# A change to a kernel

A Trainium2 kernel in raw Bass. Each change is traced through the code before it is run; then its result is given, and at the end why.

## The inputs

The reference program's inputs, by name, type and shape:

~~~text
x: float32 [16, 128, 256]
ctx_2048: float32 [16, 128, 256]
mask_BxS2_bk0: bool [16, 128]
L0_attn_W_attn: float32 [256, 768]
L0_attn_b_attn: float32 [768]
L0_attn_W_proj: float32 [256, 256]
L0_attn_b_proj: float32 [256]
L0_ffn_gate_w: float32 [704, 256]
L0_ffn_up_w: float32 [704, 256]
L0_ffn_down_w: float32 [256, 704]
L0_ffn_gate_s: float32 [704]
L0_ffn_up_s: float32 [704]
L0_ffn_down_s: float32 [256]
L1_attn_w_qkv: float32 [768, 256]
L1_attn_b_qkv: float32 [768]
L1_attn_w_out: float32 [256, 256]
L1_attn_b_out: float32 [256]
L1_xattn_norm_w: float32 [256]
L1_xattn_wq: float32 [256, 256]
L1_xattn_wk: float32 [256, 256]
L1_xattn_wv: float32 [256, 256]
L1_xattn_wo: float32 [256, 256]
L1_xattn_wg: float32 [256, 256]
L1_ffn_weight: float32 [256, 256]
L1_ffn_lora_A: float32 [8, 16, 256]
L1_ffn_lora_B: float32 [8, 256, 16]
L1_ffn_router_w: float32 [8, 256]
~~~

## The kernel

This version passes the check below. Parts that the changes do not touch are left out, as marked.

~~~python
import numpy as np
import concourse.bass as bass
from concourse import mybir
from contextlib import ExitStack
f32, bf16, u8, u32 = mybir.dt.float32, mybir.dt.bfloat16, mybir.dt.uint8, mybir.dt.uint32
ACT = mybir.ActivationFunctionType
ALU = mybir.AluOpType
AX = mybir.AxisListType
B, T, D = 16, 128, 256
U = 4
NIT = B // U
KT = D // 128
H0, HX0, H1 = 32, 8, 16
INTER, FT = 704, 6
E, R = 8, 16
MW = D + E * R + E
NEG = -1e30
LN_EPS, RMS_EPS = 1e-5, 1e-6
SLOPE = 2.0 ** (-8.0 / H0)
SCALE0, SCALEX = float(8) ** -0.5, 0.25
HD0, HD1 = 8, 16
K0 = 9 * HD0
K1 = 6 * HD1
STAGES = ["ctxT", "l0_xT", "l0_qk", "l0_r", "l0_c", "l0_ld", "l0_S", "l0_mx", "l0_P", "l0_n", "l0_o", "l0_ln",
# ... lines 25 to 29 left out
def in_order():
    order = []
    for s in STAGES:
        if s in ("m_a", "m_b"):
            continue
        if s == "m_o":
            for u in range(0, U, 2):
                order += [(g, v) for g in ("m_a", "m_b", "m_o") for v in (u, u + 1)]
            continue
        order += [(s, u) for u in range(U)]
    return order
ORDER = in_order()
SLOTS = {"sc": 2, "pr": 2, "o": 2, "p": 3}
TAKES = {
# ... lines 44 to 49 left out
def first_use():
    at, total = {}, {}
    for ring, takes in TAKES.items():
        n = 0
        for stage, u in ORDER:
            at[ring, stage, u] = n
            n += takes.get(stage, 0)
        assert n % SLOTS[ring] == 0
        total[ring] = n
    return at, total
RING_AT, RING_TOTAL = first_use()
X_USE = {"l0": 1, "x0": 2, "f": 3, "l1": 4, "c": 5}
SPLIT_USE = {"l0": 1, "x0": 2, "l1": 3, "c": 4}
MAX_USE = {"l0": 1, "x0": 2, "c": 3}
NORM_USE = {"l0": 1, "x0": 2, "f": 3, "l1": 4, "c_rms": 5, "c": 6, "m": 7}
LOADS_UP_TO = {"l0": 5, "x0": 11, "l1": 17, "c": 23}
VEC_STEPS = 144
def decoder_kernel(nc, t, out):
    ctx = ExitStack()
    with ctx:
        def sb(name, shape, dt=f32):
            return ctx.enter_context(nc.sbuf_tensor(name, shape, dt))
        def sem(name):
            return ctx.enter_context(nc.semaphore(name))
        def per_u(name):
            return [sem(f"{name}{u}") for u in range(U)]
        w_qk0, w_v0, w_p0 = sb("w_qk0", [128, KT, 512]), sb("w_v0", [128, KT, D]), sb("w_p0", [128, KT, D])
        w_gu, w_dn = sb("w_gu", [128, KT, 2 * FT * 128]), sb("w_dn", [128, FT, D])
        w_qk1, w_v1, w_o1 = sb("w_qk1", [128, KT, 512]), sb("w_v1", [128, KT, D]), sb("w_o1", [128, KT, D])
        w_qkc, w_vgc, w_oc = sb("w_qkc", [128, KT, 512]), sb("w_vgc", [128, KT, 512]), sb("w_oc", [128, KT, D])
        w_m, w_b = sb("w_m", [128, KT, MW]), sb("w_b", [128, D])
        b_qk0, b_qk1 = sb("b_qk0", [128, 4]), sb("b_qk1", [128, 4])
        bc_v0, bc_p0, bc_v1, bc_o1 = (sb(n, [128, D]) for n in ("bc_v0", "bc_p0", "bc_v1", "bc_o1"))
        norm_w = sb("norm_w", [128, KT])
        ident, identb = sb("ident", [128, 128]), sb("identb", [128, 128], bf16)
        decay = sb("decay", [128, H1, 128])
        causal_kq, alibi_qk = sb("causal_kq", [128, 128], bf16), sb("alibi_qk", [128, 128], bf16)
        key_bias, iota8 = sb("key_bias", [128, 1]), sb("iota8", [128, E])
        ones8, ones16 = sb("ones8", [128, 4, 32]), sb("ones16", [128, 2, 32])
        ones_row, minus_half = sb("ones_row", [1, 128], bf16), sb("minus_half", [128, 1])
        xc = [sb(f"xc{u}", [128, 2 * D]) for u in range(U)]
        ct = [sb(f"ct{u}", [128, KT, 128]) for u in range(U)]
        xt = [sb(f"xt{u}", [128, KT, 128]) for u in range(U)]
        qf = [sb(f"qf{u}", [128, 512]) for u in range(U)]
        pt = [sb(f"pt{u}", [128, 3, 512], bf16) for u in range(U)]
        sq = [sb(f"sq{u}", [128, 4096], bf16) for u in range(U)]
        sk = [sb(f"sk{u}", [128, 4096], bf16) for u in range(U)]
        v0 = [sb(f"v0{u}", [128, H0, 32]) for u in range(U)]
        vb = [sb(f"vb{u}", [128, H1, 32]) for u in range(U)]
        yb = [sb(f"yb{u}", [128, D]) for u in range(U)]
        nm = [sb(f"nm{u}", [128, H0]) for u in range(U)]
        st = [sb(f"st{u}", [128, 40]) for u in range(U)]
        ix = [sb(f"ix{u}", [128, 8], u32) for u in range(U)]
        mk8 = [sb(f"mk8{u}", [128, 1], u8) for u in range(U)]
        mr8 = [sb(f"mr8{u}", [1, 128], u8) for u in range(U)]
        mk = [sb(f"mk{u}", [128, 1]) for u in range(U)]
        mr = [sb(f"mr{u}", [1, 128], bf16) for u in range(U)]
        pb = sb("pb", [128, SLOTS["p"], 1024])
        sc = ctx.enter_context(nc.psum_tensor("sc", [128, 2, 1024], f32))
        pr = ctx.enter_context(nc.psum_tensor("pr", [128, 2, 512], f32))
        ob = ctx.enter_context(nc.psum_tensor("ob", [128, 2, 512], f32))
        scratch = [nc.dram_tensor(f"scratch{u}", (2 * 3 * 128 * 256,), bf16, kind="Internal").ap() for u in range(U)]
        ring_full = {r: [sem(f"{r}_full{i}") for i in range(n)] for r, n in SLOTS.items()}
        ring_free = {r: [sem(f"{r}_free{i}") for i in range(n)] for r, n in SLOTS.items()}
        w_loaded, scales_loaded, w_scaled = sem("w_loaded"), sem("scales_loaded"), sem("w_scaled")
        pads_zero, ones_set, keys_ones = sem("pads_zero"), sem("ones_set"), sem("keys_ones")
        vec_held, sp_held = sem("vec_held"), sem("sp_held")
        in_loaded, out_stored = per_u("in_loaded"), per_u("out_stored")
        x_ready, xn_ready = per_u("x_ready"), per_u("xn_ready")
        pa_ready, r_ready = per_u("pa_ready"), per_u("r_ready")
        pb_ready, parts_ready = per_u("pb_ready"), per_u("parts_ready")
        parts_stored, stack_loaded = per_u("parts_stored"), per_u("stack_loaded")
        ct_ready = per_u("ct_ready")
        mh_ready, max_loaded = per_u("mh_ready"), per_u("max_loaded")
        var_ready, rstd_ready, xb_ready = per_u("var_ready"), per_u("rstd_ready"), per_u("xb_ready")
        tanh_ready, mask_ready = per_u("tanh_ready"), per_u("mask_ready")
        gap_ready, egap_ready, axw_ready, axt_ready = per_u("gap_ready"), per_u("egap_ready"), per_u("axw_ready"), per_u("axt_ready")
        expert_ready, o_ready, vec_step = per_u("expert_ready"), per_u("o_ready"), sem("vec_step")
        weights = [(w_qk0, "w_qk0"), (w_v0, "w_v0"), (w_p0, "w_p0"), (w_gu, "w_gu"), (w_dn, "w_dn"), (w_qk1, "w_qk1"),
                   (w_v1, "w_v1"), (w_o1, "w_o1"), (w_qkc, "w_qkc"), (w_vgc, "w_vgc"), (w_oc, "w_oc"), (w_m, "w_m")]
        plain = [(w_b, "w_b"), (b_qk0, "b_qk0"), (b_qk1, "b_qk1"), (ident, "ident"), (identb, "identb"), (decay, "decay"),
                 (causal_kq, "causal_kq"), (alibi_qk, "alibi_qk"), (key_bias, "key_bias"), (iota8, "iota8"),
                 (ones8, "ones8"), (ones16, "ones16"), (norm_w, "norm_w")]
        spread = [(bc_v0, "b_v0"), (bc_p0, "b_p0"), (bc_v1, "b_v1"), (bc_o1, "b_o1")]
        N_SCALED = 2 + 4 * KT + FT + 1 + 2 * KT
        N_W = 16 * (len(weights) + len(plain) + len(spread))
        bc_gs, bc_us, bc_ds = pb[:, 0, 0:FT * 128], pb[:, 1, 0:FT * 128], pb[:, 2, 0:D]
        def ffn_space(u):
            return qf[u][:, :], pt[u][:, :, :].rearrange("p a n -> p (a n)").bitcast(f32)[:, 0:D]
        def on_all(name, n):
            return bass.AP(t[name].tensor, 0, [[0, 128], [1, n]])
        def flat(tensor, u_offset, *dims):
            return bass.AP(tensor, u_offset, [list(d) for d in dims])
        def pads(tensor, blocks, per, width):
            return bass.AP(tensor, 0, [[blocks * per * 32, 128], [per * 32, blocks], [32 + width, per], [1, width]])
        def at_slot(ring, stage, u, k=0):
            n = RING_AT[ring, stage, u] + k
            return n % SLOTS[ring], n // SLOTS[ring]
        def wait_full(eng, it, ring, stage, u, k=0):
            slot, before = at_slot(ring, stage, u, k)
            eng.wait_ge(ring_full[ring][slot], it * (RING_TOTAL[ring] // SLOTS[ring]) + (before + 1))
            return slot
        def wait_free(eng, it, ring, stage, u, k=0):
            slot, before = at_slot(ring, stage, u, k)
            eng.wait_ge(ring_free[ring][slot], it * (RING_TOTAL[ring] // SLOTS[ring]) + (before + 1))
            return slot
        def wait_attended(eng, it, stage, u):
            p, before = at_slot("p", stage, u, TAKES["p"][stage] - 1)
            eng.wait_ge(ring_free["p"][p], it * (RING_TOTAL["p"] // SLOTS["p"]) + (before + 2))
            return at_slot("o", stage, u)[0]
        def wait_use(eng, it, semaphore, use, per_iteration, step=1):
            eng.wait_ge(semaphore, it * (per_iteration * step) + use * step)
        block = ctx.enter_context(nc.Block())
        @block.sync
        def _(sp):
            sp.dma_start(bc_gs[:, 0:INTER], on_all("gate_s", INTER)).then_inc(scales_loaded, 16)
            sp.dma_start(bc_us[:, 0:INTER], on_all("up_s", INTER)).then_inc(scales_loaded, 16)
            sp.dma_start(bc_ds, on_all("down_s", D)).then_inc(scales_loaded, 16)
            for dst, name in weights:
                sp.dma_start(dst[:, :, :], t[name].rearrange("(k p) n -> p k n", p=128)).then_inc(w_loaded, 16)
            for dst, name in plain:
                dims = "p a b -> p (a b)"
                d = dst[:, :, :].rearrange(dims) if len(dst.shape) == 3 else dst[:, :]
                s = t[name].rearrange(dims) if len(dst.shape) == 3 else t[name]
                sp.dma_start(d, s).then_inc(w_loaded, 16)
            for dst, name in spread:
                sp.dma_start(dst[:, :], on_all(name, D)).then_inc(w_loaded, 16)
            def store_parts(it, u, layer, hd):
                wait_use(sp, it, parts_ready[u], SPLIT_USE[layer], 4)
                row = 128 // hd * 256
                for c in range(3):
                    for side in range(2):
                        dst = flat(scratch[u].tensor, (3 * side + c) * hd * row, (256, 128 // hd), (row, hd), (1, 256))
                        sp.dma_start(dst, pt[u][:, c, 256 * side:256 * side + 256]).then_inc(parts_stored[u], 16)
            def load_stacks(it, u, layer):
                wait_use(sp, it, parts_stored[u], SPLIT_USE[layer], 4, 96)
                dram = scratch[u].tensor
                if layer == "l0":
                    row, keys = 4096, 3 * 8 * 4096
                    for c in range(3):
                        sp.dma_start(sq[u][24 * c:24 * c + 24, :], flat(dram, c * 8 * row, (0, 3), (row, 8), (1, row)))\
                          .then_inc(stack_loaded[u], 16)
                    sp.dma_start(sk[u][0:72, :], flat(dram, keys, (0, 3), (row, 24), (1, row))).then_inc(stack_loaded[u], 16)
                    sp.dma_start(sk[u][72:74, :], t["ones2"]).then_inc(stack_loaded[u], 16)
                    return
                row, part, keys = 2048, 16 * 2048, 3 * 16 * 2048
                for first, n, c in ((0, 3, 0), (48, 2, 1), (80, 1, 2)):
                    sp.dma_start(sq[u][first:first + 16 * n, 0:2048], flat(dram, c * part, (0, n), (row, 16), (1, row)))\
                      .then_inc(stack_loaded[u], 16)
                    sp.dma_start(sk[u][first:first + 16 * n, 0:2048], flat(dram, keys, (row, 16 * n), (1, row)))\
                      .then_inc(stack_loaded[u], 16)
            def load_max(it, u, layer, rows, first):
                slot, before = at_slot("pr", f"{layer}_mx", u)
                sp.wait_ge(ring_free["pr"][slot], it * (RING_TOTAL["pr"] // 2) + (before + 2))
                for j in range(2):
                    sp.dma_start(sq[u][first + j:first + j + 1, 0:rows * 128], pt[u][0:rows, j, 0:128])\
                      .then_inc(max_loaded[u], 16)
            with sp.Fori(0, NIT) as it:
                for u in range(U):
                    b = it * U + u
                    sp.dma_start(xc[u][:, 0:D], t["x"][b]).then_inc(in_loaded[u], 16)
                    sp.dma_start(xc[u][:, D:2 * D], t["ctx"][b]).then_inc(in_loaded[u], 16)
                    sp.dma_start(mk8[u][:, :], t["mask_col"][b]).then_inc(in_loaded[u], 16)
                    sp.dma_start(mr8[u][:, :], t["mask_row"][b]).then_inc(in_loaded[u], 16)
                for stage, u in ORDER:
                    if stage == "l0_c":
                        store_parts(it, u, "l0", HD0)
                    elif stage in ("x0_c", "l1_c", "c_c"):
                        store_parts(it, u, stage[:-2], HD1)
                    elif stage in ("l0_ld", "x0_ld", "l1_ld", "c_ld"):
                        load_stacks(it, u, stage[:-3])
                    elif stage == "l0_mx":
                        load_max(it, u, "l0", H0, K0)
                    elif stage in ("x0_mx", "c_mx"):
                        load_max(it, u, stage[:-3], 16, K1)
                    elif stage == "m_ln":
                        wait_use(sp, it, o_ready[u], 1, 1)
                        sp.dma_start(out[it * U + u], qf[u][:, 0:D]).then_inc(out_stored[u], 16)
                for u in range(U):
                    wait_use(sp, it, out_stored[u], 1, 1, 16)
                    sp.sem_inc(sp_held, 1)
        @block.gpsimd
        def _(pool):
            for u in range(U):
                nc.gpsimd.memset(v0[u][:, :, :], 0.0).then_inc(pads_zero, 1)
                nc.gpsimd.memset(vb[u][:, :, :], 0.0).then_inc(pads_zero, 1)
            nc.gpsimd.memset(ones_row[:, :], 1.0).then_inc(ones_set, 1)
            nc.gpsimd.memset(minus_half[:, :], -0.5).then_inc(ones_set, 1)
            pool.wait_ge(w_loaded, N_W)
            pool.wait_ge(ones_set, 2)
            def rstd(it, u, layer):
                wait_use(pool, it, var_ready[u], NORM_USE[layer], 7)
                nc.gpsimd.tensor_tensor(st[u][:, 11:12], st[u][:, 10:11], minus_half[:, :], ALU.pow).then_inc(rstd_ready[u], 1)
            with pool.Fori(0, NIT) as it:
                for stage, u in ORDER:
                    if stage == "l0_xT":
                        wait_use(pool, it, in_loaded[u], 4, 4, 16)
                        nc.gpsimd.tensor_tensor(yb[u][:, :], xc[u][:, 0:D], bc_p0[:, :], ALU.add).then_inc(xb_ready[u], 1)
                    elif stage == "l1_xT":
                        wait_use(pool, it, x_ready[u], X_USE["f"], 5)
                        nc.gpsimd.tensor_tensor(yb[u][:, :], xc[u][:, 0:D], bc_o1[:, :], ALU.add).then_inc(xb_ready[u], 1)
                    elif stage in ("l0_o", "f_o", "l1_o", "c_o", "m_o"):
                        rstd(it, u, stage[:-2])
                    elif stage == "x0_n":
                        rstd(it, u, "x0")
# ... lines 255 to 257 left out
        def _(act):
            act.wait_ge(w_loaded, N_W)
            act.wait_ge(pads_zero, 2 * U)
            def transposed(it, u, stage, dst, ready):
                slot = wait_full(act, it, "pr", stage, u)
                src = pr[:, slot, 0:D].rearrange("p (k n) -> p k n", k=KT)
                nc.scalar.activation(dst[:, :, :], src, ACT.Copy).then_inc(ready, 1)
                return slot
            def second_part(it, u, layer):
                wait_use(act, it, r_ready[u], SPLIT_USE[layer], 4)
                nc.scalar.activation(pt[u][:, 1, :], qf[u][:, :], ACT.Copy).then_inc(pb_ready[u], 1)
            def max_high(it, u, layer, rows):
                slot = wait_full(act, it, "pr", f"{layer}_mx", u)
                nc.scalar.activation(pt[u][0:rows, 0, 0:128], pr[0:rows, slot, 0:128], ACT.Copy).then_inc(mh_ready[u], 1)
            def exps(it, u, layer, chunks, scale, bias):
                for c in range(chunks):
                    s = wait_full(act, it, "sc", f"{layer}_P", u, c)
                    p = wait_free(act, it, "p", f"{layer}_P", u, c)
                    nc.scalar.activation(pb[:, p, :], sc[:, s, :], ACT.Exp, bias=bias, scale=scale)\
                      .then_inc(ring_full["p"][p], 1)
            with act.Fori(0, NIT) as it:
                for stage, u in ORDER:
# ... lines 280 to 283 left out
                    elif stage in ("l0_xT", "f_xT", "l1_xT", "c_xT", "m_xT"):
                        slot = wait_full(act, it, "pr", stage, u)
                        src = pr[:, slot, 0:D].rearrange("p (k n) -> p k n", k=KT)
                        nc.scalar.activation(xt[u][:, :, :], src, ACT.Copy).then_inc(ring_free["pr"][slot], 1)
                    elif stage in ("l0_qk", "l1_qk"):
# ... lines 289 to 300 left out
                        nc.scalar.activation(yb[u][:, :], pr[:, slot, D:2 * D], ACT.Tanh, scale=0.5).then_inc(ring_free["pr"][slot], 1)
                    elif stage in ("l0_r", "x0_r", "l1_r", "c_r"):
                        second_part(it, u, stage[:-2])
                    elif stage == "l0_mx":
                        max_high(it, u, "l0", H0)
                    elif stage in ("x0_mx", "c_mx"):
                        max_high(it, u, stage[:-3], 16)
                    elif stage == "l0_P":
                        exps(it, u, "l0", 4, SCALE0, key_bias[:, 0:1])
                    elif stage == "x0_P":
                        exps(it, u, "x0", 4, SCALEX, 0.0)
                    elif stage == "c_P":
                        wait_use(act, it, mask_ready[u], 1, 1)
                        exps(it, u, "c", 2, SCALEX, mk[u][:, 0:1])
                    elif stage == "f_gu":
                        for c in range(2):
                            n = 512 if c == 0 else 256
                            s = wait_full(act, it, "sc", stage, u, c)
                            nc.scalar.activation(ffn_space(u)[c], sc[:, s, 0:n], ACT.Tanh, scale=0.5).then_inc(tanh_ready[u], 1)
                    elif stage == "l1_n":
                        slot = wait_attended(act, it, "l1_P", u)
                        src = ob[:, slot, 0:D].rearrange("p (k n) -> p k n", k=KT)
                        nc.scalar.activation(xt[u][:, :, :], src, ACT.Copy).then_inc(ring_free["o"][slot], 1)
                    elif stage == "m_a":
                        wait_use(act, it, gap_ready[u], 1, 1)
                        nc.scalar.activation(st[u][:, 20:21], st[u][:, 19:20], ACT.Exp).then_inc(egap_ready[u], 1)
                    elif stage == "m_b":
                        slot = wait_full(act, it, "pr", stage, u)
                        nc.scalar.activation(yb[u][:, 128:256], pr[:, slot, 0:128], ACT.Copy).then_inc(ring_free["pr"][slot], 1)
        @block.vector
        def _(dve):
            for r, n in SLOTS.items():
                for i in range(n):
                    dve.sem_inc(ring_free[r][i], 1)
            for u in range(U):
                nc.vector.memset(sk[u][96:98, :], 1.0).then_inc(keys_ones, 1)
            dve.wait_ge(w_loaded, N_W)
            dve.wait_ge(scales_loaded, 48)
            nc.vector.memset(pb[:, 0, INTER:FT * 128], 0.0).then_inc(w_scaled, 1)
            nc.vector.memset(pb[:, 1, INTER:FT * 128], 0.0).then_inc(w_scaled, 1)
            dve.wait_ge(w_scaled, 2)
            for k in range(KT):
                for first, tiles, scales, tile in ((0, 4, bc_gs, 0), (512, 4, bc_us, 0), (1024, 2, bc_gs, 4), (1280, 2, bc_us, 4)):
                    cols = w_gu[:, k, first:first + 128 * tiles]
                    nc.vector.tensor_tensor(cols, cols, scales[:, 128 * tile:128 * (tile + tiles)], ALU.mult).then_inc(w_scaled, 1)
            for j in range(FT):
                nc.vector.scalar_tensor_tensor(w_dn[:, j, :], w_dn[:, j, :], 0.5, bc_ds, ALU.mult, ALU.mult).then_inc(w_scaled, 1)
            nc.vector.tensor_scalar(w_oc[:, :, :], w_oc[:, :, :], 0.5, None, ALU.mult).then_inc(w_scaled, 1)
            for k in range(KT):
                for cols in (w_qkc[:, k, 0:D], w_vgc[:, k, D:2 * D]):
                    nc.vector.tensor_scalar(cols, cols, norm_w[:, k:k + 1], None, ALU.mult).then_inc(w_scaled, 1)
            dve.wait_ge(w_scaled, N_SCALED)
            dve.wait_ge(pads_zero, 2 * U)
            with dve.Fori(0, NIT) as it:
                steps = [0]
                def link(ins):
                    ins.then_inc(vec_step, 1)
                    steps[0] += 1
                    dve.wait_ge(vec_step, it * VEC_STEPS + steps[0])
                def link_alone(ins):
                    link(ins)
                    dve.sem_inc(vec_held, 1)
                def residual(it, u, layer, use):
                    wait_use(dve, it, pa_ready[u], use, 4)
                    nc.vector.tensor_tensor(qf[u][:, :], qf[u][:, :], pt[u][:, 0, :], ALU.subtract).then_inc(r_ready[u], 1)
                def third_part(it, u, layer):
                    wait_use(dve, it, pb_ready[u], SPLIT_USE[layer], 4)
                    nc.vector.tensor_tensor(pt[u][:, 2, :], qf[u][:, :], pt[u][:, 1, :], ALU.subtract).then_inc(parts_ready[u], 1)
                def statistics(u, src, eps):
                    link_alone(nc.vector.bn_stats(st[u][:, 0:6], src))
                    link(nc.vector.bn_aggr(st[u][:, 8:10], st[u][:, 0:6]))
                    nc.vector.tensor_scalar(st[u][:, 10:11], st[u][:, 9:10], eps, None, ALU.add).then_inc(var_ready[u], 1)
                def layer_norm(it, u, layer, dst, ready):
                    wait_use(dve, it, rstd_ready[u], NORM_USE[layer], 7)
                    nc.vector.tensor_scalar(dst, yb[u][:, :], st[u][:, 8:9], st[u][:, 11:12], ALU.subtract, ALU.mult)\
                      .then_inc(ready, 1)
                def maxima(it, u, layer, chunks):
                    for c in range(chunks):
                        s = wait_full(dve, it, "sc", f"{layer}_S", u, c)
                        if layer == "l0":
                            half, i0 = c // 2, 2 * (c % 2)
                            dst = nm[u][:, :].rearrange("p (t g i) -> p t i g", t=2, g=4)[:, half, i0:i0 + 2, :]
                            src = sc[:, s, :].rearrange("p (i g n) -> p i g n", i=2, g=4)
                        elif layer == "x0":
                            dst = nm[u][:, 4 * c:4 * c + 4]
                            src = sc[:, s, :].rearrange("p (a n) -> p a n", a=4)
                        else:
                            dst = nm[u][:, 8 * c:8 * c + 8]
                            src = sc[:, s, :].rearrange("p (a n) -> p a n", a=8)
                        ins = nc.vector.tensor_reduce(dst, src, AX.X, ALU.max, negate=True)
                        ins.then_inc(ring_free["sc"][s], 1)
                def max_low(it, u, layer, rows):
                    slot, _ = at_slot("pr", f"{layer}_mx", u)
                    wait_use(dve, it, mh_ready[u], MAX_USE[layer], 3)
                    nc.vector.tensor_tensor(pt[u][0:rows, 1, 0:128], pr[0:rows, slot, 0:128], pt[u][0:rows, 0, 0:128], ALU.subtract)\
                      .then_inc(ring_free["pr"][slot], 1)
                def add_residual(it, u, stage, x):
                    slot = wait_full(dve, it, "pr", stage, u)
                    ins = nc.vector.tensor_tensor(yb[u][:, :], pr[:, slot, 0:D], x, ALU.add)
                    ins.then_inc(ring_free["pr"][slot], 1)
                    slot, before = at_slot("pr", stage, u)
                    dve.wait_ge(ring_free["pr"][slot], it * (RING_TOTAL["pr"] // 2) + (before + 2))
                for stage, u in ORDER:
                    x = xc[u][:, 0:D]
                    if stage == "ctxT":
                        wait_use(dve, it, in_loaded[u], 4, 4, 16)
                        nc.vector.tensor_scalar(mr[u][:, :], mr8[u][:, :], -1.0, -NEG, ALU.add, ALU.mult).then_inc(mask_ready[u], 1)
                        nc.vector.tensor_scalar(mk[u][:, :], mk8[u][:, :], -1.0, -NEG, ALU.add, ALU.mult).then_inc(mask_ready[u], 1)
                    elif stage in ("l0_qk", "l1_qk"):
                        layer = stage[:-3]
                        b_qk, bc_v = (b_qk0, bc_v0) if layer == "l0" else (b_qk1, bc_v1)
                        slot = wait_full(dve, it, "pr", stage, u, 0)
                        src = pr[:, slot, :].rearrange("p (a n) -> p a n", a=4)
# ... lines 414 to 493 left out
                    elif stage == "l1_P":
                        for c in range(2):
                            s = wait_full(dve, it, "sc", stage, u, c)
                            p = wait_free(dve, it, "p", stage, u, c)
                            nc.vector.tensor_tensor(pb[:, p, :], sc[:, s, :], decay[:, 8 * c:8 * c + 8, :].rearrange("p h n -> p (h n)"), ALU.mult)\
                              .then_inc(ring_full["p"][p], 1)
                    elif stage == "m_a":
# ... lines 501 to 507 left out
                    elif stage == "m_b":
# ... lines 509 to 512 left out
                        link(nc.vector.tensor_tensor(st[u][:, 23:24], st[u][:, 22:23], st[u][:, 20:21], ALU.mult))
                        link(nc.vector.tensor_scalar(st[u][:, 0:8], iota8[:, :], st[u][:, 32:33], st[u][:, 22:23], ALU.is_equal, ALU.mult))
                        link(nc.vector.tensor_scalar(st[u][:, 24:32], iota8[:, :], st[u][:, 33:34], st[u][:, 23:24], ALU.is_equal, ALU.mult))
                        link(nc.vector.tensor_tensor(st[u][:, 0:8], st[u][:, 0:8], st[u][:, 24:32], ALU.add))
                        nc.vector.tensor_tensor(yb[u][:, 0:128].rearrange("p (e r) -> p e r", e=E),
# ... lines 518 to 529 left out
        def _(pe):
            pe.wait_ge(w_loaded, N_W)
            pe.wait_ge(w_scaled, N_SCALED)
            pe.wait_ge(ones_set, 2)
            pe.wait_ge(keys_ones, U)
            def transpose2(it, u, stage, src):
                slot = wait_free(pe, it, "pr", stage, u)
                for k in range(KT):
                    ins = nc.tensor.transpose(pr[:, slot, 128 * k:128 * k + 128], src[:, 128 * k:128 * k + 128], ident[:, :])
                ins.then_inc(ring_full["pr"][slot], 1)
            def project(it, u, stage, k, work):
                slot = wait_free(pe, it, "pr", stage, u, k)
                for cols, left, right, tiles in work:
                    for i in range(tiles):
                        ins = nc.tensor.matmul(pr[:, slot, cols], left(i), right(i), start=(i == 0), stop=(i == tiles - 1))
                ins.then_inc(ring_full["pr"][slot], 1)
            def qk_work(u, w):
                return [(slice(128 * a, 128 * a + 128), lambda i, a=a: w[:, i, 128 * a:128 * a + 128], lambda i: xt[u][:, i, :], KT)
                        for a in range(4)]
            def out_work(u, w, src, tiles=KT):
                return [(slice(0, D), lambda i: src[:, i, :], lambda i: w[:, i, :], tiles)]
            def head0(n):
                half, i, g = n // 16, n // 4 % 4, n % 4
                return (4 * half + g) * 4 + i
            def head1(n):
                half, i, g = n // 8, n // 4 % 2, n % 4
                return (4 * half + g) * 2 + i
            def scores0(it, u, stage, c, k, left, right, mask):
                s = wait_free(pe, it, "sc", stage, u, c)
                for j in range(2):
                    nc.tensor.matmul(sc[:, s, 512 * j:512 * j + 512], identb[:, :], mask[:, :].unsqueeze(1).broadcast_to([128, 4, 128]),
                                     start=True, stop=False, skip_group_check=True)
                for n in range(8):
                    h = head0(8 * c + n)
                    cols = slice(128 * h, 128 * h + 128)
                    ins = nc.tensor.matmul(sc[:, s, 128 * n:128 * n + 128], left[0:k, cols], right[0:k, cols],
                                           start=False, stop=(n % 4 == 3), skip_group_check=True)
                ins.then_inc(ring_full["sc"][s], 1)
            def scores_x(it, u, stage, c, k, left, right):
                s = wait_free(pe, it, "sc", stage, u, c)
                for n in range(2):
                    h = 2 * c + n if stage == "x0_S" else headx(2 * c + n)
                    for half in range(2):
                        a = 256 * h + 128 * half
                        ins = nc.tensor.matmul(sc[:, s, 512 * n + 256 * half:512 * n + 256 * half + 256], left[0:k, a:a + 128],
                                               right[0:k, 256 * h:256 * h + 256], start=True, stop=True)
                ins.then_inc(ring_full["sc"][s], 1)
            def headx(n):
                return 2 * (n % 4) + n // 4
            def scores1(it, u, stage, c, k, left, right, row=None):
                s = wait_free(pe, it, "sc", stage, u, c)
                if row is not None:
                    for j in range(2):
                        nc.tensor.matmul(sc[:, s, 512 * j:512 * j + 512], ones_row[:, :], row[:, :].unsqueeze(1).broadcast_to([1, 4, 128]),
                                         start=True, stop=False, skip_group_check=True)
                for n in range(8):
                    h = 8 * c + n if row is not None else head1(8 * c + n)
                    cols = slice(128 * h, 128 * h + 128)
                    ins = nc.tensor.matmul(sc[:, s, 128 * n:128 * n + 128], left[0:k, cols], right[0:k, cols],
                                           start=(row is None), stop=True, skip_group_check=True)
                ins.then_inc(ring_full["sc"][s], 1)
            def values(it, u, stage, c, chunks, todo):
# ... lines 592 to 594 left out
                for kind in range(2):
                    for g, src, cols, first, v, ones in todo:
                        w = v if kind == 0 else ones
                        if w is None:
                            continue
                        dst = cols if kind == 0 else slice(cols.start + D, cols.stop + D)
                        ins = nc.tensor.matmul(ob[32 * g:32 * g + 32, slot, dst], w, pb[:, p, src],
                                               start=(first and kind == 0), stop=True, skip_group_check=True)
                ins.then_inc(ring_free["p"][p], 1)
# ... lines 604 to 624 left out
            def attend(it, u, layer, chunks, scores):
                stage = f"{layer}_P"
                slot, before = at_slot("pr", "ctxT", u) if layer == "x0" else at_slot("pr", f"{layer}_qk", u, 1)
                pe.wait_ge(ring_free["pr"][slot], it * (RING_TOTAL["pr"] // 2) + (before + 2))
                for c in range(chunks + 1):
                    if c < chunks:
                        scores(c)
                    if c == 1:
                        wait_free(pe, it, "o", stage, u)
                    if c >= 1:
                        values(it, u, stage, c - 1, chunks, values_of(u, layer, c - 1))
            def xt_in(it, u, stage):
                slot, before = at_slot("pr", stage.split("_")[0] + "_xT", u)
                pe.wait_ge(ring_free["pr"][slot], it * (RING_TOTAL["pr"] // 2) + (before + 2))
            def stack_in(it, u, layer):
                pe.wait_ge(stack_loaded[u], it * (16 * 23) + 16 * LOADS_UP_TO[layer])
            with pe.Fori(0, NIT) as it:
                for stage, u in ORDER:
# ... lines 643 to 660 left out
                    elif stage == "c_qk":
                        xt_in(it, u, stage)
                        wait_use(pe, it, ct_ready[u], 1, 1)
                        q_and_k = qk_work(u, w_qkc)
                        q_and_k = q_and_k[:2] + [(cols, left, lambda i: ct[u][:, i, :], KT) for cols, left, _, _ in q_and_k[2:]]
                        project(it, u, stage, 0, q_and_k)
                        project(it, u, stage, 1, [(slice(0, D), lambda i: ct[u][:, i, :], lambda i: w_vgc[:, i, 0:D], KT),
                                                  (slice(D, 2 * D), lambda i: xt[u][:, i, :], lambda i: w_vgc[:, i, D:2 * D], KT)])
                    elif stage == "l0_S":
                        stack_in(it, u, "l0")
                        for c in range(4):
                            scores0(it, u, stage, c, K0, sq[u], sk[u], alibi_qk)
                    elif stage == "x0_S":
                        stack_in(it, u, "x0")
                        for c in range(4):
                            scores_x(it, u, stage, c, K1, sq[u], sk[u])
                    elif stage == "c_S":
                        stack_in(it, u, "c")
                        wait_use(pe, it, mask_ready[u], 1, 1, 2)
                        for c in range(2):
                            scores1(it, u, stage, c, K1, sq[u], sk[u], mr[u])
                    elif stage in ("l0_mx", "x0_mx", "c_mx"):
                        layer, rows = stage[:-3], H0 if stage == "l0_mx" else 16
# ... lines 684 to 687 left out
                        slot = wait_free(pe, it, "pr", stage, u)
                        nc.tensor.transpose(pr[0:rows, slot, 0:128], nm[u][:, 0:rows], ident[:, :]).then_inc(ring_full["pr"][slot], 1)
                    elif stage == "l0_P":
                        wait_use(pe, it, max_loaded[u], 1, 3, 32)
                        attend(it, u, "l0", 4, lambda c: scores0(it, u, stage, c, K0 + 2, sk[u], sq[u], causal_kq))
                    elif stage == "x0_P":
                        wait_use(pe, it, max_loaded[u], 2, 3, 32)
                        attend(it, u, "x0", 4, lambda c: scores_x(it, u, stage, c, K1 + 2, sk[u], sq[u]))
                    elif stage == "l1_P":
                        stack_in(it, u, "l1")
                        attend(it, u, "l1", 2, lambda c: scores1(it, u, stage, c, K1, sk[u], sq[u]))
                    elif stage == "c_P":
                        wait_use(pe, it, max_loaded[u], 3, 3, 32)
                        attend(it, u, "c", 2, lambda c: scores1(it, u, stage, c, K1 + 2, sk[u], sq[u]))
                    elif stage in ("l0_o", "l1_o", "c_o"):
                        layer = stage[:-2]
                        slot, before = at_slot("o", f"{layer}_P", u)
                        pe.wait_ge(ring_free["o"][slot], it * (RING_TOTAL["o"] // 2) + (before + 2))
                        project(it, u, stage, 0, out_work(u, {"l0": w_p0, "l1": w_o1, "c": w_oc}[layer], xt[u]))
                    elif stage == "f_gu":
                        xt_in(it, u, stage)
                        for c in range(2):
                            s = wait_free(pe, it, "sc", stage, u, c)
                            first, tiles = (0, 8) if c == 0 else (1024, 4)
                            for a in range(tiles):
                                for i in range(KT):
                                    ins = nc.tensor.matmul(sc[:, s, 128 * a:128 * a + 128], w_gu[:, i, first + 128 * a:first + 128 * a + 128],
                                                           xt[u][:, i, :], start=(i == 0), stop=(i == KT - 1))
                            ins.then_inc(ring_full["sc"][s], 1)
                    elif stage == "f_o":
                        for c in range(2):
                            s, before = at_slot("sc", "f_gu", u, c)
                            pe.wait_ge(ring_free["sc"][s], it * (RING_TOTAL["sc"] // 2) + (before + 2))
                        ht = sq[u][:, :].bitcast(f32)
                        slot = wait_free(pe, it, "pr", stage, u)
                        for j in range(FT):
                            ins = nc.tensor.matmul(pr[:, slot, 0:D], ht[:, 128 * j:128 * j + 128], w_dn[:, j, :], start=(j == 0), stop=(j == FT - 1))
                        ins.then_inc(ring_full["pr"][slot], 1)
                    elif stage == "m_a":
                        xt_in(it, u, stage)
                        s = wait_free(pe, it, "sc", stage, u)
                        for i in range(KT):
                            ins = nc.tensor.matmul(sc[:, s, 0:MW], xt[u][:, i, :], w_m[:, i, :], start=(i == 0), stop=(i == KT - 1), skip_group_check=True)
                        ins.then_inc(ring_full["sc"][s], 1)
                    elif stage == "m_b":
                        wait_use(pe, it, axw_ready[u], 1, 1)
                        slot = wait_free(pe, it, "pr", stage, u)
                        nc.tensor.transpose(pr[:, slot, 0:128], yb[u][:, 0:128], ident[:, :]).then_inc(ring_full["pr"][slot], 1)
                    elif stage == "m_o":
                        slot, before = at_slot("pr", "m_b", u)
                        pe.wait_ge(ring_free["pr"][slot], it * (RING_TOTAL["pr"] // 2) + (before + 2))
                        s, _ = at_slot("sc", "m_a", u)
                        nc.tensor.matmul(sc[:, s, 0:D], yb[u][:, 128:256], w_b[:, :], start=False, stop=True, skip_group_check=True)\
                          .then_inc(expert_ready[u], 1)
def layouts(a):
    import ml_dtypes
    bf = ml_dtypes.bfloat16
    def heads(hd):
        p = np.arange(128)
        return np.concatenate([(2 * (p // hd) + tile) * hd + p % hd for tile in range(2)])
    def tiled(v):
        return np.ascontiguousarray(v.reshape(-1, 128).T)
    p0, p1 = heads(HD0), heads(HD1)
    q0, k0 = p0, D + p0
    q1, k1 = p1, D + p1
    wa, ba = a["L0_attn_W_attn"], a["L0_attn_b_attn"]
    w1, b1 = a["L1_attn_w_qkv"].T, a["L1_attn_b_qkv"]
    wide = np.zeros((D, FT * 128 - INTER), np.float32)
    g, up = np.concatenate([a["L0_ffn_gate_w"].T, wide], 1), np.concatenate([a["L0_ffn_up_w"].T, wide], 1)
    down = np.concatenate([a["L0_ffn_down_w"].T, np.zeros((FT * 128 - INTER, D), np.float32)], 0)
    mask = a["mask_BxS2_bk0"]
    start = 2.0 ** (-2.0 ** (-(np.log2(H1) - 3)))
    slopes = np.array([start ** (i + 1) for i in range(H1)], np.float32)
    lam = np.exp(-slopes).astype(np.float32)
    i = np.arange(128)
    diff = (i[None, :] - i[:, None]).astype(np.float32)
    n = np.arange(H1)
    order = (4 * (n // 8) + n % 4) * 2 + n // 4 % 2
    decay = np.where(diff[:, None, :] >= 0, lam[order][None, :, None] ** np.maximum(diff, 0)[:, None, :], 0).astype(np.float32)
    causal = np.where(diff >= 0, 0.0, NEG)
    alibi = np.where(diff.T <= 0, NEG, 0.0)
    alibi = np.where(i[None, :] <= i[:, None], i[None, :] * (SLOPE / SCALE0), NEG)
    ones8, ones16 = np.zeros((128, 4, 32), np.float32), np.zeros((128, 2, 32), np.float32)
    for j in range(4):
        ones8[:, j, 8 * j:8 * j + 8] = 1
    for j in range(2):
        ones16[:, j, 16 * j:16 * j + 16] = 1
    return {
        "x": a["x"], "ctx": a["ctx_2048"], "mask_col": mask.reshape(B, 128, 1), "mask_row": mask.reshape(B, 1, 128),
        "w_qk0": wa[:, np.concatenate([q0, k0])], "w_v0": wa[:, 2 * D:], "w_p0": a["L0_attn_W_proj"],
        "b_qk0": tiled(ba[np.concatenate([q0, k0])]), "b_v0": ba[2 * D:], "b_p0": a["L0_attn_b_proj"],
        "w_gu": np.concatenate([g[:, :512], up[:, :512], g[:, 512:], up[:, 512:]], 1), "w_dn": down,
        "gate_s": a["L0_ffn_gate_s"], "up_s": a["L0_ffn_up_s"], "down_s": a["L0_ffn_down_s"],
        "w_qk1": w1[:, np.concatenate([q1, k1])], "w_v1": w1[:, 2 * D:], "w_o1": a["L1_attn_w_out"].T,
        "b_qk1": tiled(b1[np.concatenate([q1, k1])]), "b_v1": b1[2 * D:], "b_o1": a["L1_attn_b_out"],
        "norm_w": tiled(a["L1_xattn_norm_w"]),
        "w_qkc": np.concatenate([a["L1_xattn_wq"].T[:, p1], a["L1_xattn_wk"].T[:, p1]], 1),
        "w_vgc": np.concatenate([a["L1_xattn_wv"].T, a["L1_xattn_wg"].T], 1), "w_oc": a["L1_xattn_wo"].T,
        "w_m": np.concatenate([a["L1_ffn_weight"].T, a["L1_ffn_lora_A"].reshape(E * R, D).T, a["L1_ffn_router_w"].T], 1),
        "w_b": a["L1_ffn_lora_B"].transpose(0, 2, 1).reshape(E * R, D),
        "ident": np.eye(128, dtype=np.float32), "identb": np.eye(128).astype(bf), "decay": decay,
        "causal_kq": causal.astype(bf), "alibi_qk": alibi.astype(bf), "key_bias": (i * SLOPE).astype(np.float32).reshape(128, 1),
        "iota8": np.tile(np.arange(E, dtype=np.float32), (128, 1)), "ones8": ones8, "ones16": ones16,
        "ones2": np.ones((2, 4096), bf),
    }
def kernel(**inputs):
    import concourse.bacc as bacc
    from concourse.bass_utils import run_bass_kernel_spmd
    nc = bacc.Bacc("TRN2", target_bir_lowering=False, num_devices=1)
    arrays, t = {}, {}
    for name, a in layouts({k: np.asarray(v) for k, v in inputs.items()}).items():
        a = np.ascontiguousarray(a)
        arrays[f"in_{name}"] = a
        t[name] = nc.dram_tensor(f"in_{name}", a.shape, mybir.dt.from_np(a.dtype), kind="ExternalInput").ap()
    out = nc.dram_tensor("out", (B, T, D), f32, kind="ExternalOutput").ap()
    decoder_kernel(nc, t, out)
    r = run_bass_kernel_spmd(nc, [arrays], core_ids=[0])
    return r.results[0]["out"]
~~~

## The check

Each version is built for the chip and then run in the instruction-level simulator with its race detector on. The run must end, and the outputs must be finite and agree with the reference within bounds. A version can fail by a data race, a semaphore race, a deadlock, NaN or inf, wrong values, a read of memory that it has not written, or a refusal by the build. The simulator fills memory that was never written with NaN and refuses most reads of bytes that still belong to an earlier tile. The race detector takes semaphore waits and drains, with what follows from them, as order. Queue order serves between TensorE's matmuls and transposes, except in the row-tile case below; on another engine it does not order a compute instruction's write after an earlier compute instruction's read, whatever the distance. It also counts as data races, when nothing orders them, two engines on one PSUM bank and 32-partition quadrant, reads included; two matmuls from different row tiles of one tiling mode into one bank and quadrant; and two Pool instructions in which different Q7 cores both read or both write the same 16 partitions, the cores being counted from each operand's start partition. A wait on an engine's compute instruction covers its earlier compute instructions. Most reads of SBUF or PSUM bytes last written under another tensor's name are refused, padding included.

## Change 1, to the kernel above

~~~diff
--- before.py
+++ after.py
@@ -125,13 +125,14 @@
         tanh_ready, mask_ready = per_u("tanh_ready"), per_u("mask_ready")
         gap_ready, egap_ready, axw_ready, axt_ready = per_u("gap_ready"), per_u("egap_ready"), per_u("axw_ready"), per_u("axt_ready")
         expert_ready, o_ready, vec_step = per_u("expert_ready"), per_u("o_ready"), sem("vec_step")
+        wide_masks = [pb[:, 2, D + 128 * i:D + 128 * i + 128] for i in range(2)]
         weights = [(w_qk0, "w_qk0"), (w_v0, "w_v0"), (w_p0, "w_p0"), (w_gu, "w_gu"), (w_dn, "w_dn"), (w_qk1, "w_qk1"),
                    (w_v1, "w_v1"), (w_o1, "w_o1"), (w_qkc, "w_qkc"), (w_vgc, "w_vgc"), (w_oc, "w_oc"), (w_m, "w_m")]
-        plain = [(w_b, "w_b"), (b_qk0, "b_qk0"), (b_qk1, "b_qk1"), (ident, "ident"), (identb, "identb"), (decay, "decay"),
-                 (causal_kq, "causal_kq"), (alibi_qk, "alibi_qk"), (key_bias, "key_bias"), (iota8, "iota8"),
+        plain = [(w_b, "w_b"), (b_qk0, "b_qk0"), (b_qk1, "b_qk1"), (ident, "ident"), (decay, "decay"), (wide_masks[0], "causal_kq"),
+                 (wide_masks[1], "alibi_qk"), (key_bias, "key_bias"), (iota8, "iota8"),
                  (ones8, "ones8"), (ones16, "ones16"), (norm_w, "norm_w")]
         spread = [(bc_v0, "b_v0"), (bc_p0, "b_p0"), (bc_v1, "b_v1"), (bc_o1, "b_o1")]
-        N_SCALED = 2 + 4 * KT + FT + 1 + 2 * KT
+        N_SCALED = 2 + 4 * KT + FT + 3 + 1 + 2 * KT
         N_W = 16 * (len(weights) + len(plain) + len(spread))
         bc_gs, bc_us, bc_ds = pb[:, 0, 0:FT * 128], pb[:, 1, 0:FT * 128], pb[:, 2, 0:D]
         def ffn_space(u):
@@ -190,7 +191,7 @@
                         sp.dma_start(sq[u][24 * c:24 * c + 24, :], flat(dram, c * 8 * row, (0, 3), (row, 8), (1, row)))\
                           .then_inc(stack_loaded[u], 16)
                     sp.dma_start(sk[u][0:72, :], flat(dram, keys, (0, 3), (row, 24), (1, row))).then_inc(stack_loaded[u], 16)
-                    sp.dma_start(sk[u][72:74, :], t["ones2"]).then_inc(stack_loaded[u], 16)
+                    sp.dma_start(sk[u][72:74, :], sk[u][96:98, :]).then_inc(stack_loaded[u], 16)
                     return
                 row, part, keys = 2048, 16 * 2048, 3 * 16 * 2048
                 for first, n, c in ((0, 3, 0), (48, 2, 1), (80, 1, 2)):
@@ -204,6 +205,7 @@
                 for j in range(2):
                     sp.dma_start(sq[u][first + j:first + j + 1, 0:rows * 128], pt[u][0:rows, j, 0:128])\
                       .then_inc(max_loaded[u], 16)
+            sp.wait_ge(keys_ones, U)
             with sp.Fori(0, NIT) as it:
                 for u in range(U):
                     b = it * U + u
@@ -345,6 +347,8 @@
                     nc.vector.tensor_tensor(cols, cols, scales[:, 128 * tile:128 * (tile + tiles)], ALU.mult).then_inc(w_scaled, 1)
             for j in range(FT):
                 nc.vector.scalar_tensor_tensor(w_dn[:, j, :], w_dn[:, j, :], 0.5, bc_ds, ALU.mult, ALU.mult).then_inc(w_scaled, 1)
+            for narrow, wide in ((causal_kq, wide_masks[0]), (alibi_qk, wide_masks[1]), (identb, ident)):
+                nc.vector.tensor_copy(narrow[:, :], wide[:, :]).then_inc(w_scaled, 1)
             nc.vector.tensor_scalar(w_oc[:, :, :], w_oc[:, :, :], 0.5, None, ALU.mult).then_inc(w_scaled, 1)
             for k in range(KT):
                 for cols in (w_qkc[:, k, 0:D], w_vgc[:, k, D:2 * D]):
@@ -740,8 +744,6 @@
                         nc.tensor.matmul(sc[:, s, 0:D], yb[u][:, 128:256], w_b[:, :], start=False, stop=True, skip_group_check=True)\
                           .then_inc(expert_ready[u], 1)
 def layouts(a):
-    import ml_dtypes
-    bf = ml_dtypes.bfloat16
     def heads(hd):
         p = np.arange(128)
         return np.concatenate([(2 * (p // hd) + tile) * hd + p % hd for tile in range(2)])
@@ -765,7 +767,6 @@
     order = (4 * (n // 8) + n % 4) * 2 + n // 4 % 2
     decay = np.where(diff[:, None, :] >= 0, lam[order][None, :, None] ** np.maximum(diff, 0)[:, None, :], 0).astype(np.float32)
     causal = np.where(diff >= 0, 0.0, NEG)
-    alibi = np.where(diff.T <= 0, NEG, 0.0)
     alibi = np.where(i[None, :] <= i[:, None], i[None, :] * (SLOPE / SCALE0), NEG)
     ones8, ones16 = np.zeros((128, 4, 32), np.float32), np.zeros((128, 2, 32), np.float32)
     for j in range(4):
@@ -785,10 +786,9 @@
         "w_vgc": np.concatenate([a["L1_xattn_wv"].T, a["L1_xattn_wg"].T], 1), "w_oc": a["L1_xattn_wo"].T,
         "w_m": np.concatenate([a["L1_ffn_weight"].T, a["L1_ffn_lora_A"].reshape(E * R, D).T, a["L1_ffn_router_w"].T], 1),
         "w_b": a["L1_ffn_lora_B"].transpose(0, 2, 1).reshape(E * R, D),
-        "ident": np.eye(128, dtype=np.float32), "identb": np.eye(128).astype(bf), "decay": decay,
-        "causal_kq": causal.astype(bf), "alibi_qk": alibi.astype(bf), "key_bias": (i * SLOPE).astype(np.float32).reshape(128, 1),
+        "ident": np.eye(128, dtype=np.float32), "decay": decay,
+        "causal_kq": causal.astype(np.float32), "alibi_qk": alibi.astype(np.float32), "key_bias": (i * SLOPE).astype(np.float32).reshape(128, 1),
         "iota8": np.tile(np.arange(E, dtype=np.float32), (128, 1)), "ones8": ones8, "ones16": ones16,
-        "ones2": np.ones((2, 4096), bf),
     }
 def kernel(**inputs):
     import concourse.bacc as bacc
~~~

### Trace

1. The diff, in order.
 - a: `wide_masks` names two views of `pb` slot 2, columns 256..383 and 384..511, fp32.
 - b: `plain` drops `identb` and sends `causal_kq` and `alibi_qk` into those views.
 - c: `N_SCALED` gains 3.
 - d: in `load_stacks` for l0, the source of `sk[u][72:74, :]` becomes `sk[u][96:98, :]` instead of DRAM `ones2`.
 - e: SP gets `sp.wait_ge(keys_ones, U)` before its loop.
 - f: DVE gets three `tensor_copy` instructions, each incrementing `w_scaled`.
 - g: `layouts` drops `bf`, the first `alibi`, `identb` and `ones2`; the two masks become float32.

2. Names and shapes for a and b. `pb` is created by `sb("pb", [128, 3, 1024])` before the new line, and `D` is 256. Each view is [128, 128], so the `plain` loop takes the two-dimensional branch with `dst[:, :]` and `t[name]`. `bc_gs[:, 0:INTER]` already slices a view of this kind. Both DMA sides are fp32 after g, so the SP queue is not asked for a cast, which the Trainium skill's DMA page allows only from GpSimd. The shapes and dtypes agree.

3. Do the mask loads hit other bytes in `pb`? Slot 2 holds `bc_ds` in columns 0..255, or bytes 0..1023 of the slot. The masks take bytes 1024..1535 and 1536..2047. `bc_gs` and `bc_us` are in slots 0 and 1, and their memsets cover columns 704..767 there. Nothing overlaps.

4. `w_loaded` count. `plain` now has w_b, b_qk0, b_qk1, ident, decay, two masks, key_bias, iota8, ones8, ones16 and norm_w: 12 entries. N_W = 16 * (12 + 12 + 4) = 448, and the loops issue 28 DMAs of 16. DVE waits for all 448 before the copies, so no partial count on the shared semaphore is relied on. `ident` and both wide masks have landed by then.

5. `w_scaled` count, with FT * 128 = 768 and so FT = 6. The instructions are: memsets 2, w_gu 2 * 4 = 8, w_dn 6, copies 3, w_oc 1, norm_w 2 * 2 = 4, for a total of 24. The constant is 2 + 8 + 6 + 3 + 1 + 4 = 24. The earlier `dve.wait_ge(w_scaled, 2)` precedes every increment after the second, so only the memsets can meet it. PE and DVE both wait for 24. The counts match exactly.

6. Are the copies legal, and are neighbours safe? Each is one SBUF fp32 input and one SBUF bf16 output, both at partition 0. There is no second SBUF tensor input, so the DVE different-quadrant hang cannot come from them as the first instruction. Their neighbours write `w_dn` before and `w_oc` after, which are disjoint from `ident`, `pb` columns 256..511 and the three narrow tensors. The copies depend on nothing that DVE itself wrote.

7. Who reads the narrow masks and `identb`? The printed readers are PE matmuls in `scores0`, reached after `pe.wait_ge(w_scaled, N_SCALED)`. PE had waited only on `w_loaded` for their contents before; now the 24 covers the copies. The printed ACT and Pool code names none of them. Some ACT, DVE and PE lines are omitted and cannot be checked.

8. Can slot 2 of `pb` be overwritten while a copy still reads a wide mask? DVE raises `ring_free["p"]` at its very start, so `wait_free` alone would let ACT in early. In `exps`, however, ACT first runs `wait_full(act, it, "sc", ...)`. For the first trip at chunk 0 that needs PE's increment after `scores0`, and PE issues nothing before `w_scaled` reaches 24. By the third chunk, which takes p slot 2 if the unit starts at 0, the same holds. DVE's own writes in l1_P come after its wait for 24. The chain copy → `w_scaled` → PE → `sc` full → ACT orders the overwrite.

9. New read in d, first trip. Who wrote `sk[u][96:98, :]`? DVE: `nc.vector.memset(sk[u][96:98, :], 1.0).then_inc(keys_ones, 1)`, for u = 0..3, over all 4096 columns. SP waits for 4 before the loop, so all four memsets are finished. The same tensor name is both written and read, in bf16. Source rows 96, 97 and destination rows 72, 73 are disjoint, 8192 bytes per row each. Both sides have partitions in dim 0.

10. Do rows 96 and 97 stay ones through later trips? The l0 loads write rows 0..71 and 72..73. The other layers write `sk` rows 0..47, 48..79 and 80..95, columns 0..2047. None reaches 96. The passing kernel reads rows 96 and 97 in x0_P and c_P with k = K1 + 2 = 98, but only in columns 0..2047, because head 7 of x0 ends at 2048 and head 15 of c ends at 2048. Columns 2048..4095 are newly relied on, for l0 heads 16..31. The printed code's only writer there is the memset; the FFN hidden tensor is in `sq`, via `ht = sq[u][:, :].bitcast(f32)`. Whether an omitted DVE or ACT line puts something in those columns is not visible. On the printed lines, trips it = 0, 1 and 3 see ones alike.

11. Ordering of the destination write. Rows 72..73 were written at this same point before, behind `wait_use(sp, it, parts_stored[u], ...)`, and the next reader, PE `stack_in`, waits for 16 * 5 on `stack_loaded`. The l0 loads are three `sq`, one `sk` stack and this one: 5 DMAs, 80 increments. Issue time and count are the same as with `ones2`. The only new access is the source read, and concurrent PE reads of rows 96..97 do not conflict with it, being reads of SBUF.

12. Could the wait in e deadlock? SP reaches it after issuing every scale and weight load. DVE does its `sk` memsets before any wait; the `sem_inc` loop ahead of them needs nothing. So 4 arrives unconditionally. PE's wait on the same semaphore for 4 only reads it, and nothing decrements it. There is no cycle, and all four increments come in order from one engine.

13. Values. causal is 0 or -1e30, now rounded to bf16 on the chip; it is finite in bf16. The identity is exact. alibi_qk goes through float32 first, so at most a last-bit difference could appear, and it feeds only the l0_S scores, whose maxima are used as a shift in l0_P. For the removed first `alibi` line, the second assignment replaced it at once. In `layouts`, `bf` has no remaining user: its uses were identb, causal, alibi and ones2, all changed. `t["ones2"]` has no printed reader left.

14. Weighing. No count, order or operand came out wrong. The riskiest new access is the DMA read of `sk[u][96:98, :]`, closed by `sp.wait_ge(keys_ones, U)` and by the layer loads ending at row 95. Next is the reuse of `pb` slot 2, closed by PE's `w_scaled` wait ahead of the `sc` full chain. The remaining doubt is omitted code touching `sk` columns from 2048 upwards. The forecast is that this version passes.

Verdict before the run: it passes the check (chance of passing: 92 in 100).

### Result

The version passed the check.

## Why change 1 passed

A near version failed with a data race:

~~~text
RaceCondition: Single-core race (core 0)
WRITE(pb) without proper synchronization with prior op WRITE(pb) that updates scales_loaded to 48, but this WRITE only waited on scales_loaded >= 0. Both are SDMA packets (numbered per (queue, engine) ring, over the whole run, in the order their producers registered them): prior is packets on HWDGE queue of SP (qSPDynamicHW) engines 0,1,2,3,4,5,6,7,8,9,10,11,12,13,14,15 (#2 on engine 0); current is packets on HWDGE queue of SP (qSPDynamicHW) engines 0,1,2,3,4,5,6,7,8,9,10,11,12,13,14,15 (#20 on engine 0): same ring (engine 0), but no packet from #2 up to (not including) #20 carries DMB or WB,  [cut]
[cut]
~~~

From that version to this one:

~~~diff
--- before.py
+++ after.py
@@ -126,5 +126,5 @@
         gap_ready, egap_ready, axw_ready, axt_ready = per_u("gap_ready"), per_u("egap_ready"), per_u("axw_ready"), per_u("axt_ready")
         expert_ready, o_ready, vec_step = per_u("expert_ready"), per_u("o_ready"), sem("vec_step")
-        wide_masks = [pb[:, 2, 128 * i:128 * i + 128] for i in range(2)]
+        wide_masks = [pb[:, 2, D + 128 * i:D + 128 * i + 128] for i in range(2)]
         weights = [(w_qk0, "w_qk0"), (w_v0, "w_v0"), (w_p0, "w_p0"), (w_gu, "w_gu"), (w_dn, "w_dn"), (w_qk1, "w_qk1"),
                    (w_v1, "w_v1"), (w_o1, "w_o1"), (w_qkc, "w_qkc"), (w_vgc, "w_vgc"), (w_oc, "w_oc"), (w_m, "w_m")]
~~~

The tight place is slot 2 of `pb`, which now holds three setup loads at once. `bc_ds` is `pb[:, 2, 0:D]`, columns 0 to 255. The line `wide_masks = [pb[:, 2, D + 128 * i:D + 128 * i + 128] for i in range(2)]` puts the masks in columns 256 to 383 and 384 to 511. SP issues all these loads with no wait between them, so only disjoint columns keep them correct.

The near version left out `D +`, so the masks took columns 0 to 127 and 128 to 255, all inside `bc_ds`. The message names a write of `pb` against the earlier write that raises `scales_loaded` to 48. That is the third scale load, `bc_ds`; the later write is likely the `causal_kq` load. The deciding rule is in the message and in the Trainium skill's DMA page: a shared queue does not order a DMA's write after an earlier DMA's write. Ordering them alone would not have helped, since the masks would have replaced the down scales that DVE multiplies into `w_dn` (not run).

Afterwards DVE waits for `w_loaded` at 448 before the copies, and PE waits for `w_scaled` at 24 before the matmuls whose results let ACT overwrite the slot. The source rows 96 and 97 of `sk` are set by memset, and SP waits for `keys_ones` at 4; no printed load into `sk` reaches past row 95, and the `l0` ones stop at row 73.

On a chip. No chip run of this version is shown, and a pass in the simulator leaves that open.

The trace in hindsight. The forecast was right. Step 3 decided the place the near version got wrong: it put `bc_ds` in columns 0..255 and the masks in 256..511, and found no overlap. Steps 4, 5 and 8 closed the load count of 448, the scaling count of 24 and the later reuse of the slot; steps 9 and 10 closed the new source read. Steps 7 and 10 left doubts on omitted lines; the pass shows no refused read or wrong value from them in the simulator, but does not print those lines.

To carry over. When setup loads borrow part of a buffer that already receives another unwaited load, compute the column ranges of every DMA into that slot, because issue from the same queue does not order their writes.
